# A change to a kernel

A Trainium2 kernel in raw Bass. Each change is traced through the code before it is run; then its result is given, and at the end why.

## The inputs

From the reference program:

~~~python
kernel_name = 'mk_adj_preln_d4_adj_r2_af1c97'
~~~

The reference program's inputs, by name, type and shape:

~~~text
x: float32 [1354, 256]
adj: float32 [1354, 1354]
L0_gnn_weight: float32 [256, 256]
L0_gnn_learnable_diag_1: float32 [256]
L0_gnn_bias: float32 [256]
L1_gnn_W_sa: float32 [256, 256]
L1_gnn_a_sa: float32 [1, 512]
L1_gnn_W_gcnb: float32 [256, 256]
L1_gnn_b_gcnb: float32 [256]
L1_gnn_Wa: float32 [1, 512]
L1_gnn_ba: float32 [1]
L1_gnn_Wb: float32 [1, 512]
L1_gnn_bb: float32 [1]
L2_gnn_W_stack: float32 [2, 256, 512]
L3_gnn_W1: float32 [256, 64]
L3_gnn_W2: float32 [64, 64]
L3_gnn_W3: float32 [256, 64]
L3_gnn_U1: float32 [2, 256, 256]
L3_gnn_U2: float32 [2, 256, 256]
L3_gnn_U3: float32 [2, 256, 256]
L3_gnn_gamma: float32 [256]
L3_gnn_beta: float32 [256]
~~~

## The kernel

This version passes the check below. Parts that the changes do not touch are left out, as marked.

~~~python
from contextlib import ExitStack
import concourse.bass as bass
from concourse import mybir
F32 = mybir.dt.float32
F32R = mybir.dt.float32r
U32 = mybir.dt.uint32
ALU = mybir.AluOpType
ACT = mybir.ActivationFunctionType
AX = mybir.AxisListType
P = 128
N = 1354
NT = -(-N // P)
NP = NT * P
D = 256
KB = D // P
BANK = 512
# ... lines 17 to 25 left out
COARSE_BITS = {"A0": 5, "A1": 8}
ACT_TILES = 4
# ... lines 28 to 33 stand in the diff
WPREP = {name: k + 1 for k, name in enumerate(["L0", "L1", "L1r", "L2a", "L2b", "L3s", "L3u", "L3q", "L3a"])}
NORM = {name: k + 1 for k, name in enumerate(["L0", "L1", "L2", "L3", "end"])}
def wait(eng, sem, value):
    if isinstance(value, int) and value <= 0:
        return
    eng.wait_ge(sem, value)
def pipeline(eng, *steps, peel=3, first=0, ring=2):
    def turn(t, place, static):
        for lag, step in steps:
# ... lines 43 to 54 left out
def later(step, first):
    def rest(t, place):
        if not isinstance(t, int) or t >= first:
            step(t, place)
    return rest
# ... lines 60 to 62 left out
def build(nc, x, adjT, w0, d0, b0, w_sa, a_sa, w_gc, b_gc, wa, ba, wb, bb, w_l2, w1, w2, w3, u1, u2, u3, gamma,
          beta, out):
    with ExitStack() as ctx:
        def sb(name, shape, dt=F32, at=ctx):
            return at.enter_context(nc.sbuf_tensor(name, shape, dt))
        def sem(name):
            return ctx.enter_context(nc.semaphore(name))
# ... lines 70 to 75 stand in the diff
        SL = sb("strip_lo_buf", [P, 2, NT, P], F32R)
        TMP = sb("tmp", [P, NP])
        WH = sb("w_hi_buf", [P, KB, 520], F32R)
        WL = sb("w_lo_buf", [P, KB, 520], F32R)
        W12 = sb("w12", [P, KB, 64])
        ident = sb("ident", [P, P])
        onezero = sb("onezero", [P, NT, 2])
# ... lines 83 to 93 left out
        den, rden, ra = (small[:, 15 + k, :] for k in range(3))
# ... lines 95 to 102 left out
        vab = sb("vab", [P, NT, 3])
        tab = sb("tab", [P, NT, 2])
        bab = sb("bab", [P, 2])
        d1 = sb("d1", [P, KB])
        hT_H = SH[:, 0, 0:KB * RT, :].rearrange("p (k r) i -> p k r i", k=KB)
        hT_L = SL[:, 0, 0:KB * RT, :].rearrange("p (k r) i -> p k r i", k=KB)
        rows_in = TMP[:, 0:RT * D].rearrange("p (r d) -> p r d", r=RT)
        raw = TMP[:, 0:KB * 520].rearrange("p (k n) -> p k n", k=KB)
        strip = TMP[:, :].rearrange("p (j i) -> p j i", j=NT)
        expt = [Y[:, :, :].rearrange("p t d -> p (t d)")[:, b * NP:(b + 1) * NP] for b in range(2)]
        l1_strip = [*expt, TMP[:, :]]
# ... lines 114 to 121 stand in the diff
                wlr = sb("w_left_right", [P, KB, 2], F32, s1)
                abc = sb("a_bcast", [P, 2 * D], F32, s1)
                bgc = sb("b_gcnb_bcast", [P, D], F32, s1)
                junk = sb("junk", [P, D], F32, s1)
                U1B = sb("u_rows_l1", [P, NT, D], F32, s1)
# ... lines 127 to 132 left out
            with ExitStack() as s3:
                G2H = sb("feat3_hi", [P, NT, D], F32R, s3)
                G2L = sb("feat3_lo", [P, NT, D], F32R, s3)
# ... lines 136 to 157 left out
        SC = ctx.enter_context(nc.psum_tensor("scores", [P, 3 * BANK], F32))
        TP = ctx.enter_context(nc.psum_tensor("turned_ps", [P, 3 * BANK], F32))
        OUT = [ctx.enter_context(nc.psum_tensor(f"out{b}", [P, BANK], F32)) for b in range(2)]
        pbank = [[SC[:, 0:BANK], SC[:, BANK:2 * BANK], SC[:, 2 * BANK:]],
                 [OUT[0][:, :], OUT[1][:, :], TP[:, 2 * BANK:]]]
# ... lines 163 to 165 left out
        ld_adj, ld_small, ld_l1, ld_w, ld_late, stored = (sem(n) for n in (
            "ld_adj", "ld_small", "ld_l1", "ld_w", "ld_late", "stored"))
        consts = sem("consts")
        raw_ready = sem("raw_ready")
        w_hi, w_lo = sem("w_hi"), sem("w_lo")
        w12_t, w12_c, w12_m, w12_d = (sem(n) for n in ("w12_t", "w12_c", "w12_m", "w12_d"))
# ... lines 172 to 176 left out
        projected = sem("projected")
        proj_hi, proj_read = sem("proj_hi"), sem("proj_read")
        strip_hi, strip_lo = sem("strip_hi"), sem("strip_lo")
        gathered, gather_read = sem("gathered"), sem("gather_read")
        q_staged, scored, maxed, exped = (sem(n) for n in ("q_staged", "scored", "maxed", "exped"))
        strip_turned, masked, kept = sem("strip_turned"), sem("masked"), sem("kept")
        z_summed, scored_z, e_raw = sem("z_summed"), sem("lrelu_made"), sem("e_raw")
        gate_in, gate_out = sem("gate_in"), sem("gate_out")
# ... lines 185 to 195 left out
        dve_mid, dve_tail, dve_seq = (sem(n) for n in ("dve_mid", "dve_tail", "dve_seq"))
# ... lines 197 to 200 left out
        def jrows(tile):
            return tile[:, 0:NP].rearrange("p (j i) -> p j i", j=NT)
# ... lines 203 to 214 left out
        def cols(t):
            return bass.ds(t * P, P)
        @block.sync
        def _(sp):
# ... lines 219 to 232 left out
            sp.dma_start(raw[:, :, D + 6:D + 6 + D], w_rows(w_sa)).then_inc(ld_w, 16)
            for c, (w, half) in enumerate([(wa, 0), (wb, 0), (wa, 1), (wb, 1)]):
                sp.dma_start(raw[:, :, D + c:D + c + 1],
                             w[0:1, half * D:(half + 1) * D].rearrange("a (k p) -> p k a", p=P),
                             allow_slow_non_contiguous=True).then_inc(ld_w, 16)
            sp.wait_ge(turned, PJ["L1"] + NT)
            sp.dma_start(raw[:, :, 0:64], w_rows(w1)).then_inc(ld_w, 16)
# ... lines 240 to 250 stand in the diff
            sp.wait_ge(w_lo, WPREP["L3s"])
            sp.dma_start(raw[:, :, 0:D], w_rows(u1[1])).then_inc(ld_w, 16)
            sp.dma_start(raw[:, :, D:2 * D], w_rows(u2[1])).then_inc(ld_w, 16)
            sp.wait_ge(gathered, GA["L3t"] + NT)
            sp.dma_start(raw[:, :, 128:192], w_rows(w3)).then_inc(ld_w, 16)
            sp.dma_start(gam[:, :], gamma.rearrange("(a n) -> a n", a=1).broadcast_to([P, D])).then_inc(ld_late, 16)
            sp.dma_start(bet[:, :], beta.rearrange("(a n) -> a n", a=1).broadcast_to([P, D])).then_inc(ld_late, 16)
# ... lines 258 to 267 left out
        LD = {}
# ... lines 269 to 274 left out
        def _(pool):
            pool.memset(ident[:, :], 0.0).then_inc(consts, 1)
            pool.memset(onezero[:, :, :], 0.0).then_inc(consts, 1)
# ... lines 278 to 280 left out
            pool.memset(onezero[:, :, 0:1], 1.0).then_inc(consts, 1)
            pool.memset(same_tile[:, :, 1:9], 1.0).then_inc(consts, 1)
# ... lines 283 to 293 stand in the diff
                def step(t, b):
                    wait(pool, scored, s0 + t - 1)
                    pool.tensor_copy(dst_hi(b), src_hi[:, 0:kb, cols(t)])
                    pool.tensor_copy(dst_lo(b), src_lo[:, 0:kb, cols(t)]).then_inc(q_staged, 1)
                return step
            def q_l2(s0):
# ... lines 300 to 323 stand in the diff
            ins.then_inc(adj_plus, 1)
            for name, pj in (("A0", "L3q"), ("A1", "L3a")):
                pool.wait_ge(proj_read, PJ[pj] + NT)
                pool.wait_ge(proj_hi, PJ[pj] + NT)
# ... lines 328 to 333 left out
        def _(act):
            def split_w(name, dst, src):
                act.wait_ge(raw_ready, WPREP[name])
                act.activation(dst, src, ACT.Copy).then_inc(w_hi, 1)
# ... lines 338 to 341 left out
            def stage_norm(p0):
                def step(t, r):
                    wait(act, turned, p0 + t - 3)
                    act.activation(rows_in[:, r:r + 1, :], X[:, bass.ds(t, 1), :], ACT.Relu,
                                   bias=nmr[:, bass.ds(t, 1)], scale=rstd[:, bass.ds(t, 1)]).then_inc(staged, 1)
                return step
            def stage_copy(p0, src):
                def step(t, r):
                    wait(act, turned, p0 + t - 3)
                    act.activation(rows_in[:, r:r + 1, :], src[:, bass.ds(t, 1), :], ACT.Copy).then_inc(staged, 1)
                return step
            def turn(p0):
                def step(t, r):
                    wait(act, turned, p0 + t + 1)
                    wait(act, projected, p0 + t - 2 - r % 2)
                    act.activation(hT_H[:, :, r, :], turned_bank(r % 2), ACT.Copy).then_inc(turn_hi, 1)
                return step
            def evac(p0, *parts):
                def step(t, r):
                    wait(act, projected, p0 + t + 1)
                    ins = None
                    for part in parts:
                        done = part(t, r)
                        ins = ins if done is None else done
                    ins.then_inc(proj_hi, 1)
                return step
            def project_rows(p0, stage, *parts, peel=7, before=()):
                pipeline(act, (2, turn(p0)), (0, stage), *before, (4, evac(p0, *parts)), peel=peel, ring=RT)
# ... lines 370 to 375 left out
            def copy_part(dst, bank, c0, n, scale=None):
                def part(t, r):
                    b = r % 2
                    if scale is None:
                        return act.activation(dst(t), pbank[b][bank][:, c0:c0 + n], ACT.Copy)
# ... lines 381 to 396 stand in the diff
                    wait(act, maxed, s0 + t + 1)
                    wait(act, strip_turned, s0 + t - 1)
                    act.activation(expt[b][:, 0:N], SC[:, 0:N], ACT.Exp, bias=nmax[:, bass.ds(t, 1)],
                                   accum_out=zsum[:, bass.ds(t, 1)]).then_inc(exped, 1)
                return step
            split_w("L0", WH[:, :, 0:2 * D], raw[:, :, 0:2 * D])
            for loaded in ld_x:
# ... lines 404 to 438 stand in the diff
            def norm_h(t, r=0):
                act.activation(H[:, bass.ds(t, 1), :], X[:, bass.ds(t, 1), :], ACT.Relu, bias=nmr[:, bass.ds(t, 1)],
                               scale=rstd[:, bass.ds(t, 1)]).then_inc(h_rows, 1)
            for name in ("L2a", "L2b"):
                if name == "L2b":
                    split_w("L2b", WH[:, :, 0:2 * D], raw[:, :, 0:2 * D])
                    act.wait_ge(gather_read, GA["L2a"] + NT)
                act.wait_ge(w_lo, WPREP[name])
                act.wait_ge(gathered, GA[name])
                project_rows(
                    PJ[name], stage_norm(PJ[name]) if name == "L2a" else stage_copy(PJ[name], H), copy_part(lambda t: FH[:, bass.ds(t, 1), 0:D], 0, 0, D),
                    turned_part(lambda c, n: TH[:, :, bass.ds(c, n)], 2),
# ... lines 451 to 474 stand in the diff
            project_rows(
                PJ["L3q"], stage_copy(PJ["L3q"], H), lambda t, r: act.activation(relu_sum[:, bass.ds(t, 1)], var[:, bass.ds(t, 1)], ACT.Copy),
                turned_part(lambda c, n: TQH[:, :, bass.ds(c, n)], 1))
            def exp_a(s0):
                def step(t, b):
                    wait(act, maxed, s0 + t + 1)
                    act.activation(E[:, bass.ds(t, 1), :], [SC, TP][b][:, 0:N], ACT.Exp, bias=nmax[:, bass.ds(t, 1)],
                                   accum_out=zsum[:, bass.ds(t, 1)]).then_inc(exped, 1)
                return step
            def coarse(name):
                out2 = UA[:, :, :].rearrange("p t d -> p (t d)")
                before = COARSE_BITS["A0"] if name == "A1" else 0
                with act.Fori(0, COARSE_BITS[name], 1) as i:
                    act.wait_ge(cand_ready, i + (before + 1))
                    for k in range(2 * ACT_TILES):
                        t = DVE_TILES + k // 2
                        if k >= 2:
                            act.wait_ge(act_step, i * (2 * ACT_TILES) + (before * 2 * ACT_TILES + k - 1))
# ... lines 493 to 508 stand in the diff
            project_rows(
                PJ["L3a"], stage_copy(PJ["L3a"], UA), copy_part(lambda t: H[:, bass.ds(t, 1), :], 0, D, D),
                turned_part(lambda c, n: TQH[:, :, bass.ds(c, n)], 1))
# ... lines 512 to 518 stand in the diff
            def last(t):
                act.activation(Y[:, bass.ds(t, 1), :], Y[:, bass.ds(t, 1), :], ACT.Identity,
                               bias=nmr[:, bass.ds(t, 1)], scale=rstd[:, bass.ds(t, 1)]).then_inc(fin_a, 1)
            each_tile(act, last)
        @block.tensor
        def _(pe):
# ... lines 525 to 549 left out
            def turned_blocks(t, r, wh, wl, blocks):
                ins = None
                for k in range(blocks):
                    _, n = turned_width(t, r)
                    if n:
                        bank = pbank[r // 2][1 + k // 2]
                        ins = rows_times_turned(r + 1 - n // P, r + 1, bank[:, (k % 2) * n:(k % 2 + 1) * n], wh, wl, k * P)
                return ins
            def project(p0, body):
                def step(t, r):
                    wait(pe, turn_lo, p0 + t + 1)
                    wait(pe, turn_hi, p0 + t + 1)
                    wait(pe, proj_read, p0 + t - 1)
                    wait(pe, proj_hi, p0 + t - 1)
                    body(t, r).then_inc(projected, 1)
# ... lines 565 to 575 stand in the diff
                                ins = pe.matmul(OUT[b][:, c0:c0 + n], left[:, b, j, :], right[:, j, 0:n],
# ... lines 577 to 586 stand in the diff
                return step
            def scores_l2(s0):
                def step(t, b):
                    wait(pe, q_staged, s0 + t + 1)
                    wait(pe, exped, s0 + t)
# ... lines 592 to 598 left out
            def turn_l2(s0, m0):
                def step(t, b):
                    wait(pe, exped, s0 + t + 1)
                    wait(pe, masked, m0 + t)
                    for j in range(NT):
                        ins = pe.transpose(TP[:, j * P:(j + 1) * P], expt[b][:, j * P:(j + 1) * P], ident[:, :])
                    ins.then_inc(strip_turned, 1)
                return step
            def scores_a(s0):
                def step(t, b):
                    wait(pe, q_staged, s0 + t + 1)
                    wait(pe, exped, s0 + t - 1)
                    for c, n in CHUNKS:
                        for m, (q, k2) in enumerate([(AQH, TQH), (AQL, TQH), (AQH, TQL)]):
                            ins = pe.matmul([SC, TP][b][:, c:c + n], q[:, b, :], k2[:, 1, c:c + n], start=(m == 0),
# ... lines 614 to 623 stand in the diff
                return step
            one = (0, FH, FL, D)
            pe.wait_ge(consts, 7)
            pe.wait_ge(w_lo, WPREP["L0"])
# ... lines 628 to 634 stand in the diff
                bank = pbank[r % 2]
                rows_times(r, bank[0][:, 0:D + 6], WH, WL, 0, D + 6)
# ... lines 637 to 639 left out
            pe.wait_ge(proj_read, PJ["L1"] + NT)
            pe.wait_ge(proj_hi, PJ["L1"] + NT)
            pe.wait_ge(raw_ready, WPREP["L1r"])
            pe.wait_ge(ld_w, LD["L1r"])
# ... lines 644 to 646 left out
            pe.wait_ge(w12_c, 1)
            for k in range(KB):
# ... lines 649 to 656 stand in the diff
                return ins if both is None else both
            for name in ("L2a", "L2b"):
                pe.wait_ge(w_lo, WPREP[name])
                pe.wait_ge(w12_d, 1)
                pe.wait_ge(gather_read, GA[name])
                pe.wait_ge(masked, MSK[name])
                if name != "L2a":
                    pe.wait_ge(exped, SCO[name])
# ... lines 665 to 673 stand in the diff
                rows_times(r, pbank[r % 2][0], WH, WL, 0, 2 * D)
                return rows_times(r, pbank[r % 2][1], VH, VL, 0, 2 * D)
# ... lines 676 to 682 stand in the diff
                ins = rows_times(r, pbank[r % 2][0], WH, WL, 0, 2 * D)
                both = turned_blocks(t, r, VQH, VQL, 2)
# ... lines 685 to 689 left out
            for name, pj in (("A0", "L3q"), ("A1", "L3a")):
                pe.wait_ge(proj_read, PJ[pj] + NT)
                pe.wait_ge(proj_hi, PJ[pj] + NT)
                pipeline(pe, (0, scores_a(SCO[name])))
                for k, (c0, c1) in enumerate([(0, 1), (1, 3)]):
# ... lines 695 to 701 stand in the diff
                    project_rows(PJ["L3a"], proj_l3a)
        @block.vector
        def _(dve):
            seq = [0]
            def then(ins):
                seq[0] += 1
                ins.then_inc(dve_seq, 1)
                dve.wait_ge(dve_seq, seq[0])
            base = {}
            def chain(s, per_tile):
                b0_ = base.get(id(s), 0)
                base[id(s)] = b0_ + NT * per_tile
                def link(t, k, ins):
                    ins.then_inc(s, 1)
                    dve.wait_ge(s, t * per_tile + (b0_ + k))
                return link
# ... lines 718 to 728 left out
            def split_w(name, dst, src, hi):
                dve.wait_ge(w_hi, WPREP[name])
                dve.tensor_tensor(dst, src, hi.bitcast(F32), ALU.subtract).then_inc(w_lo, 1)
            def turn(p0):
                def step(t, r):
                    wait(dve, turn_hi, p0 + t + 1)
                    wait(dve, projected, p0 + t - 2 - r % 2)
                    dve.tensor_tensor(hT_L[:, :, r, :], turned_bank(r % 2), hT_H[:, :, r, :].bitcast(F32),
                                      ALU.subtract).then_inc(turn_lo, 1)
# ... lines 738 to 742 left out
            def mark(s):
                tick().then_inc(s, 1)
            def evac(p0, body):
                def step(t, r):
                    wait(dve, projected, p0 + t + 1)
                    wait(dve, proj_hi, p0 + t + 1)
                    body(t, r).then_inc(proj_read, 1)
                return step
            def project_rows(p0, body, peel=7):
                pipeline(dve, (2, turn(p0)), (4, evac(p0, body)), peel=peel, ring=RT)
            def lo_of_turned(t, r, dst_lo, dst_hi, banks):
                ins = None
                for c, n, src, which in turned_products(t, r, banks):
                    ins = lo(dst_lo[:, which, bass.ds(c, n)], src, dst_hi[:, which, bass.ds(c, n)])
# ... lines 757 to 766 stand in the diff
                def step(t, b):
                    wait(dve, gathered, g0 + t + 1)
                    body(t, b).then_inc(gather_read, 1)
                return step
            one = lambda a, t: a[:, bass.ds(t, 1)]
            row = lambda a, t, n=D: a[:, bass.ds(t, 1), 0:n]
# ... lines 773 to 779 left out
            dve.wait_ge(ld_w, LD["L0"])
            for k in range(KB):
                ins = dve.tensor_scalar(raw[:, k, D:2 * D], raw[:, k, 0:D], d1[:, k:k + 1], None, ALU.mult)
            ins.then_inc(raw_ready, 1)
            split_w("L0", WL[:, :, 0:2 * D], raw[:, :, 0:2 * D], WH[:, :, 0:2 * D])
            norm_stats("L0")
# ... lines 786 to 799 stand in the diff
                for side in range(2):
                    then(dve.tensor_tensor_reduce(out=junk[:, :], in0=raw[:, k, D + 6:D + 6 + D],
                                                  in1=abc[:, side * D:(side + 1) * D], scale=1.0, scalar=0.0,
                                                  op0=ALU.mult, op1=ALU.add, accum_out=wlr[:, k, side:side + 1]))
            dve.tensor_copy(raw[:, :, D + 4:D + 5], wlr[:, :, 1:2])
# ... lines 805 to 818 stand in the diff
            then(dve.tensor_scalar(colsum, colsum, 1.0, 1e-12, ALU.add, ALU.max))
# ... lines 820 to 880 stand in the diff
            norm_stats("L2")
            for b in range(2):
# ... lines 883 to 885 left out
            for name in ("L2a", "L2b"):
# ... lines 887 to 897 left out
                def top(t, b):
                    wait(dve, scored, SCO[name] + t + 1)
# ... lines 900 to 907 stand in the diff
                    wait(dve, exped, SCO[name] + t + 1)
                    link2(t, 1, dve.reciprocal(one(rz, t), one(zsum, t)))
# ... lines 910 to 919 left out
            dve.wait_ge(gather_read, GA["L2b"] + NT)
            norm_stats("L3")
            dve.tensor_copy(FH[:, :, D:D + 2], onezero[:, :, :])
            dve.tensor_scalar(FL[:, :, D:D + 2], onezero[:, :, :], 0.0, None, ALU.mult)
# ... lines 924 to 930 stand in the diff
                then(lo(FL[:, t0:t1, 0:D], H[:, t0:t1, :], FH[:, t0:t1, 0:D]))
            mark(adj_plus)
            split_w("L3s", WL[:, :, 0:2 * D], raw[:, :, 0:2 * D], WH[:, :, 0:2 * D])
# ... lines 934 to 946 stand in the diff
                b = r % 2
# ... lines 948 to 956 left out
            dve.wait_ge(proj_read, PJ["L3s"] + NT)
            link_t3 = chain(dve_tail, 1)
            def read_l3t(t, b):
                link_t3(t, 1, dve.scalar_tensor_tensor(out=row(Y, t), in0=OUT[b][:, 0:D], scalar=one(rrow, t),
# ... lines 961 to 967 stand in the diff
            dve.memset(raw[:, :, 64:128], 0.0)
            dve.memset(raw[:, :, 192:256], 0.0).then_inc(raw_ready, 1)
# ... lines 970 to 975 left out
            for name in ("A0", "A1"):
# ... lines 977 to 986 left out
                def search(s, turns, base, own):
# ... lines 988 to 991 left out
                    def search_turn(i):
# ... lines 993 to 1004 left out
                        first = done[0]
# ... lines 1006 to 1221 left out
~~~

## The check

Each version is built for the chip and then run in the instruction-level simulator with its race detector on. The run must end, and the outputs must be finite and agree with the reference within bounds. A version can fail by a data race, a semaphore race, a deadlock, NaN or inf, wrong values, a read of memory that it has not written, or a refusal by the build. The simulator fills memory that was never written with NaN and refuses most reads of bytes that still belong to an earlier tile.

## Change 1, to the kernel above

~~~diff
--- before.py
+++ after.py
@@ -28,6 +28,9 @@
 DVE_TILES = NT - ACT_TILES
 PJ = {name: NT * k for k, name in enumerate(["L0", "L1", "L2a", "L2b", "L3s", "L3q", "L3a"])}
 GA = {name: NT * k for k, name in enumerate(["L0", "L1b", "L1a", "L2a", "L2b", "L3s", "L3t", "A0", "A1"])}
+STR = {name: NT * k for k, name in enumerate(["L2a", "L2b", "L3s", "L3t", "A0", "A1"])}
+GAL1A = [GA["L1b"] + 2 * t + 2 for t in range(NT)]
+GAL1B = [GA["L1b"] + 2 * t + 1 for t in range(NT)]
 SCO = {name: NT * k for k, name in enumerate(["L2a", "L2b", "A0", "A1"])}
 MSK = {name: NT * k for k, name in enumerate(["L1a", "L2a", "L2b"])}
 KEEP = {name: NT * k for k, name in enumerate(["A0", "A1"])}
@@ -70,6 +73,9 @@
         X = sb("x_rows", [P, NT, D])
         H = sb("h_rows", [P, NT, D])
         Y = sb("y_rows", [P, NT, D])
+        with ExitStack() as whole:
+            F1 = sb("feat1", [P, NT, D + 2], F32, whole)
+            F2 = sb("feat2", [P, NT, D + 2], F32, whole)
         FH = sb("feat_hi", [P, NT, D + 2], F32R)
         FL = sb("feat_lo", [P, NT, D + 2], F32R)
         SH = sb("strip_hi_buf", [P, 2, NT, P], F32R)
@@ -114,8 +120,6 @@
         with ExitStack() as scope:
             AT = sb("adj_t", [P, NT, NP], F32, scope)
             with ExitStack() as s1:
-                F2H = sb("feat2_hi", [P, NT, D + 2], F32R, s1)
-                F2L = sb("feat2_lo", [P, NT, D + 2], F32R, s1)
                 SLB = sb("s_left", [P, NP], F32, s1)
                 WrH = sb("w_left_hi", [P, KB, P], F32R, s1)
                 WrL = sb("w_left_lo", [P, KB, P], F32R, s1)
@@ -240,11 +244,11 @@
             sp.dma_start(raw[0:64, 0, 64:128], w2).then_inc(ld_w, 16)
             sp.wait_ge(w12_m, 1)
             sp.dma_start(raw[:, :, 0:2 * D], w_rows(w_l2[0])).then_inc(ld_w, 16)
-            sp.wait_ge(strip_lo, GA["L2a"] + NT)
-            sp.wait_ge(strip_hi, GA["L2a"] + NT)
+            sp.wait_ge(strip_lo, STR["L2a"] + NT)
+            sp.wait_ge(strip_hi, STR["L2a"] + NT)
             sp.dma_start(raw[:, :, 0:2 * D], w_rows(w_l2[1])).then_inc(ld_w, 16)
-            sp.wait_ge(strip_lo, GA["L2b"] + NT)
-            sp.wait_ge(strip_hi, GA["L2b"] + NT)
+            sp.wait_ge(strip_lo, STR["L2b"] + NT)
+            sp.wait_ge(strip_hi, STR["L2b"] + NT)
             sp.dma_start(raw[:, :, 0:D], w_rows(u1[0])).then_inc(ld_w, 16)
             sp.dma_start(raw[:, :, D:2 * D], w_rows(u2[0])).then_inc(ld_w, 16)
             sp.wait_ge(w_hi, WPREP["L3s"])
@@ -283,11 +287,11 @@
             pool.memset(same_tile[:, :, 0:1], 0.0).then_inc(consts, 1)
             pool.affine_select(out=real[:, :], in_=onezero[:, 0, 1:2], compare_op=ALU.is_ge, fill=1.0,
                                base=-(N - (NT - 1) * P), pattern=[[0, 1]], channel_multiplier=1).then_inc(consts, 1)
-            def lo_of_tmp(g0, src):
-                def step(t, b):
-                    wait(pool, strip_hi, g0 + t + 1)
-                    wait(pool, gathered, g0 + t - 1)
-                    pool.tensor_tensor(SL[:, b, :, :], jrows(src[t % 3 if len(src) == 3 else b]), SH[:, b, :, :].bitcast(F32),
+            def lo_of_tmp(name, src):
+                def step(t, b):
+                    wait(pool, strip_hi, STR[name] + t + 1)
+                    wait(pool, gathered, GA[name] + t - 1)
+                    pool.tensor_tensor(SL[:, b, :, :], jrows(src[b]), SH[:, b, :, :].bitcast(F32),
                                        ALU.subtract).then_inc(strip_lo, 1)
                 return step
             def stage_q(s0, kb, src_hi, src_lo, dst_hi, dst_lo):
@@ -300,24 +304,10 @@
                 return stage_q(s0, KB, TH, TL, lambda b: QH[:, b, :, :], lambda b: QL[:, b, :, :])
             def q_a(s0):
                 return stage_q(s0, 1, TQH, TQL, lambda b: AQH[:, b:b + 1, :], lambda b: AQL[:, b:b + 1, :])
-            pool.wait_ge(projected, PJ["L1"] + NT)
-            def sum_z(t, b):
-                if t >= 3:
-                    pool.wait_ge(strip_hi, GA["L1a"] + t - 2)
-                    pool.wait_ge(strip_lo, GA["L1a"] + t - 2)
-                if t == 2:
-                    pool.wait_ge(w_hi, WPREP["L2a"])
-                    pool.wait_ge(w_lo, WPREP["L2a"])
-                pool.tensor_tensor(
-                    jrows(l1_strip[t % 3]), SLB[:, cols(t)].rearrange("p (a i) -> p a i", a=1).broadcast_to([P, NT, P]),
-                    vab[:, :, 2:3].broadcast_to([P, NT, P]), ALU.add).then_inc(z_summed, 1)
-            pool.wait_ge(proj_read, PJ["L1"] + NT)
-            pool.wait_ge(proj_hi, PJ["L1"] + NT)
-            pipeline(pool, (0, sum_z), (2, lo_of_tmp(GA["L1a"], l1_strip)), peel=NT)
             for name in ("L2a", "L2b"):
                 pool.wait_ge(proj_read, PJ[name] + NT)
                 pool.wait_ge(proj_hi, PJ[name] + NT)
-                pipeline(pool, (0, q_l2(SCO[name])), (2, lo_of_tmp(GA[name], [TMP, TMP])))
+                pipeline(pool, (0, q_l2(SCO[name])), (2, lo_of_tmp(name, [TMP, TMP])))
             pool.wait_ge(masked, MSK["L2b"] + NT)
             for t in range(NT):
                 ins = pool.tensor_tensor(AT[:, t, t * P:(t + 1) * P], AT[:, t, t * P:(t + 1) * P], ident[:, :], ALU.add)
@@ -381,16 +371,16 @@
                     return act.activation(dst(t), pbank[b][bank][:, c0:c0 + n], ACT.Copy,
                                           scale=scale[:, bass.ds(t, 1)])
                 return part
-            def hi_of_adj(g0):
-                def step(t, b):
-                    wait(act, gathered, g0 + t - 1)
+            def hi_of_adj(name):
+                def step(t, b):
+                    wait(act, gathered, GA[name] + t - 1)
                     act.activation(SH[:, b, :, :], AT[:, :, cols(t)], ACT.Copy).then_inc(strip_hi, 1)
                 return step
-            def hi_of_tmp(g0, m0, src):
-                def step(t, b):
-                    wait(act, masked, m0 + t + 1)
-                    wait(act, gathered, g0 + t - 1)
-                    act.activation(SH[:, b, :, :], jrows(src[t % 3 if len(src) == 3 else b]), ACT.Copy).then_inc(strip_hi, 1)
+            def hi_of_tmp(name, src):
+                def step(t, b):
+                    wait(act, masked, MSK[name] + t + 1)
+                    wait(act, gathered, GA[name] + t - 1)
+                    act.activation(SH[:, b, :, :], jrows(src[b]), ACT.Copy).then_inc(strip_hi, 1)
                 return step
             def exp_l2(s0):
                 def step(t, b):
@@ -404,35 +394,43 @@
                 act.wait_ge(loaded, 16)
             root("L0")
             act.wait_ge(w_lo, WPREP["L0"])
-            project_rows(PJ["L0"], stage_norm(PJ["L0"]), copy_part(lambda t: FH[:, bass.ds(t, 1), 0:D], 0, D, D))
+            project_rows(PJ["L0"], stage_norm(PJ["L0"]), copy_part(lambda t: F1[:, bass.ds(t, 1), 0:D], 0, D, D))
             act.wait_ge(projected, PJ["L0"] + NT)
-            act.wait_ge(ld_adj, 16 * NT)
-            for t in range(2):
-                hi_of_adj(GA["L0"])(t, t)
             split_w("L1", WH[:, :, 0:D + 6 + D], raw[:, :, 0:D + 6 + D])
             act.activation(WrH[:, :, :], wlr[:, :, 0:1].broadcast_to([P, KB, P]), ACT.Copy).then_inc(w_hi, 1)
-            act.activation(F2H[:, :, D:D + 2], onezero[:, :, :], ACT.Copy)
-            pipeline(act, (0, hi_of_adj(GA["L0"])), first=2)
+            act.activation(F2[:, :, D:D + 2], onezero[:, :, :], ACT.Copy)
             act.wait_ge(gathered, GA["L0"] + NT)
             root("L1")
             act.wait_ge(w_lo, WPREP["L1r"])
             project_rows(
-                PJ["L1"], stage_norm(PJ["L1"]), copy_part(lambda t: FH[:, bass.ds(t, 1), 0:D + 2], 0, 0, D + 2),
-                copy_part(lambda t: F2H[:, bass.ds(t, 1), 0:D], 1, 0, D),
+                PJ["L1"], stage_norm(PJ["L1"]), copy_part(lambda t: F1[:, bass.ds(t, 1), 0:D + 2], 0, 0, D + 2),
                 copy_part(lambda t: SLB[:, cols(t)], 2, 0, P))
             act.wait_ge(projected, PJ["L1"] + NT)
-            pipeline(act, (0, hi_of_adj(GA["L1b"])))
-            def exp_l1(t, b):
-                wait(act, scored_z, t + 1)
+            act.wait_ge(proj_read, PJ["L1"] + NT)
+            def z_l1(t):
+                if t >= 3:
+                    act.wait_ge(gathered, GAL1A[t - 3])
+                z = jrows(l1_strip[t % 3])
+                for j in range(NT):
+                    ins = act.activation(z[:, j, :], SLB[:, cols(t)], ACT.Identity, bias=vab[:, j, 2:3])
+                ins.then_inc(z_summed, 1)
+            def exp_l1(t):
+                act.wait_ge(scored_z, t + 1)
                 act.activation(l1_strip[t % 3], l1_strip[t % 3], ACT.Exp, scale=-1.0).then_inc(e_raw, 1)
-            for t in range(2):
-                exp_l1(t, t)
+            def gate_l1(t):
+                act.wait_ge(gate_in, t + 1)
+                act.activation(tab[:, t, :], tab[:, t, :], ACT.Exp, scale=-1.0).then_inc(gate_out, 1)
+            z_l1(0)
+            for t in range(NT):
+                if t + 1 < NT:
+                    z_l1(t + 1)
+                exp_l1(t)
+                if t >= 1:
+                    gate_l1(t - 1)
+            gate_l1(NT - 1)
             split_w("L2a", WH[:, :, 0:2 * D], raw[:, :, 0:2 * D])
-            act.wait_ge(gate_in, 1)
-            act.activation(tab[:, :, :], tab[:, :, :], ACT.Sigmoid).then_inc(gate_out, 1)
-            pipeline(act, (0, later(exp_l1, 2)), (1, hi_of_tmp(GA["L1a"], MSK["L1a"], l1_strip)), peel=NT)
             for t0, t1 in PIECES:
-                act.wait_ge(gather_read, GA["L1a"] + t1)
+                act.wait_ge(gather_read, GAL1A[t1 - 1])
                 act.activation(U1B[:, t0:t1, :], U1B[:, t0:t1, :], ACT.Sigmoid).then_inc(sig_out, 1)
             root("L2")
             act.wait_ge(x_l1, 1)
@@ -451,24 +449,24 @@
                     before=[(1, norm_h)] if name == "L2a" else [])
                 act.wait_ge(pads, 1)
                 act.wait_ge(projected, PJ[name] + NT)
-                pipeline(act, (0, exp_l2(SCO[name])), (1, hi_of_tmp(GA[name], MSK[name], [TMP, TMP])))
+                pipeline(act, (0, exp_l2(SCO[name])), (1, hi_of_tmp(name, [TMP, TMP])))
             act.wait_ge(gathered, GA["L2b"] + NT)
             act.wait_ge(adj_plus, 1)
             for t in range(2):
-                hi_of_adj(GA["L3s"])(t, t)
+                hi_of_adj("L3s")(t, t)
             root("L3")
             each_tile(act, norm_h)
             split_w("L3s", WH[:, :, 0:2 * D], raw[:, :, 0:2 * D])
-            pipeline(act, (0, hi_of_adj(GA["L3s"])), first=2)
+            pipeline(act, (0, hi_of_adj("L3s")), first=2)
             split_w("L3u", VH[:, :, :], raw[:, :, 0:2 * D])
             act.wait_ge(gather_read, GA["L3s"] + NT)
-            act.wait_ge(gate_in, 2)
+            act.wait_ge(gate_in, NT + 1)
             act.wait_ge(w_lo, WPREP["L3u"])
             project_rows(
                 PJ["L3s"], stage_copy(PJ["L3s"], UG), copy_part(lambda t: FH[:, bass.ds(t, 1), 0:D], 1, 0, D, rrow),
                 copy_part(lambda t: G2H[:, bass.ds(t, 1), :], 1, D, D, rcol))
             act.wait_ge(projected, PJ["L3s"] + NT)
-            pipeline(act, (0, hi_of_adj(GA["L3t"])))
+            pipeline(act, (0, hi_of_adj("L3t")))
             split_w("L3q", VQH[:, :, :], raw[:, :, 0:D])
             act.wait_ge(gather_read, GA["L3t"] + NT)
             act.wait_ge(w_lo, WPREP["L3q"])
@@ -493,16 +491,16 @@
                         act.activation(out2[:, (k % 2) * N:(k % 2 + 1) * N], E[:, t, :],
                                        [ACT.Relu, ACT.Sign][k % 2], bias=nudged[:, t:t + 1],
                                        accum_out=[relu_sum, sign_sum][k % 2][:, t:t + 1]).then_inc(act_step, 1)
-            def strip_of_turned(g0, s0):
-                def step(t, b):
-                    wait(act, strip_turned, s0 + t + 1)
-                    wait(act, gathered, g0 + t - 1)
+            def strip_of_turned(name):
+                def step(t, b):
+                    wait(act, strip_turned, SCO[name] + t + 1)
+                    wait(act, gathered, GA[name] + t - 1)
                     act.activation(KT[:, b, :, :], turned_a[b], ACT.Copy).then_inc(strip_hi, 1)
                 return step
             pipeline(act, (0, exp_a(SCO["A0"])))
             coarse("A0")
             act.wait_ge(projected, PJ["L3q"] + NT)
-            pipeline(act, (0, strip_of_turned(GA["A0"], SCO["A0"])))
+            pipeline(act, (0, strip_of_turned("A0")))
             split_w("L3a", WH[:, :, 0:2 * D], raw[:, :, 0:2 * D])
             act.wait_ge(gather_read, GA["A0"] + NT)
             act.wait_ge(w_lo, WPREP["L3a"])
@@ -512,7 +510,7 @@
             pipeline(act, (0, exp_a(SCO["A1"])))
             coarse("A1")
             act.wait_ge(projected, PJ["L3a"] + NT)
-            pipeline(act, (0, strip_of_turned(GA["A1"], SCO["A1"])))
+            pipeline(act, (0, strip_of_turned("A1")))
             act.wait_ge(var_ready, NORM["end"])
             act.activation(std[:, :], var[:, :], ACT.Sqrt).then_inc(std_ready, 1)
             act.wait_ge(norm_ready, NORM["end"])
@@ -565,11 +563,11 @@
                 return step
             def project_rows(p0, body, peel=7):
                 pipeline(pe, (1, turn(p0)), (3, project(p0, body)), peel=peel, ring=RT)
-            def gather(g0, *groups):
-                def step(t, b):
-                    wait(pe, strip_hi, g0 + t + 1)
-                    wait(pe, strip_lo, g0 + t + 1)
-                    wait(pe, gather_read, g0 + t - 1)
+            def gather(name, *groups):
+                def step(t, b):
+                    wait(pe, strip_hi, STR[name] + t + 1)
+                    wait(pe, strip_lo, STR[name] + t + 1)
+                    wait(pe, gather_read, GA[name] + t - 1)
                     for c0, fh, fl, n in groups:
                         for m, (left, right) in enumerate([(SH, fh), (SL, fh), (SH, fl)]):
                             for j in range(NT):
@@ -577,10 +575,30 @@
                                                 start=(m == 0 and j == 0), stop=(m == 2 and j == NT - 1))
                     ins.then_inc(gathered, 1)
                 return step
-            def gather_whole(g0):
-                def step(t, b):
-                    wait(pe, strip_hi, g0 + t + 1)
-                    wait(pe, gather_read, g0 + t - 1)
+            def gather_adj(bank, features, t, n):
+                for j in range(NT):
+                    ins = pe.matmul(bank[:, 0:n], AT[:, j, cols(t)], features[:, j, 0:n], start=(j == 0),
+                                    stop=(j == NT - 1))
+                ins.then_inc(gathered, 1)
+            def gather_l0(t, b):
+                wait(pe, gather_read, GA["L0"] + t - 1)
+                gather_adj(OUT[b], F1, t, D)
+            def gather_l1b(t):
+                if t >= 1:
+                    pe.wait_ge(gather_read, GAL1B[t - 1])
+                gather_adj(OUT[0], F1, t, D + 2)
+            def gather_l1a(t):
+                pe.wait_ge(masked, t + 1)
+                if t >= 1:
+                    pe.wait_ge(gather_read, GAL1A[t - 1])
+                for j in range(NT):
+                    ins = pe.matmul(OUT[1][:, 0:D + 1], jrows(l1_strip[t % 3])[:, j, :], F2[:, j, 0:D + 1],
+                                    start=(j == 0), stop=(j == NT - 1))
+                ins.then_inc(gathered, 1)
+            def gather_whole(name):
+                def step(t, b):
+                    wait(pe, strip_hi, STR[name] + t + 1)
+                    wait(pe, gather_read, GA[name] + t - 1)
                     for j in range(NT):
                         ins = pe.matmul(OUT[b][:, 0:D], KT[:, b, j, :], H[:, j, :], start=(j == 0), stop=(j == NT - 1))
                     ins.then_inc(gathered, 1)
@@ -614,10 +632,10 @@
                                             stop=(m == 2))
                     ins.then_inc(scored, 1)
                 return step
-            def turn_a(s0, k0, g0):
-                def step(t, b):
-                    wait(pe, kept, k0 + t + 1)
-                    wait(pe, strip_hi, g0 + t - 1)
+            def turn_a(name):
+                def step(t, b):
+                    wait(pe, kept, KEEP[name] + t + 1)
+                    wait(pe, strip_hi, STR[name] + t - 1)
                     for j in range(NT):
                         ins = pe.transpose(turned_a[b][:, j, :], kept_t[b][:, j * P:(j + 1) * P], ident[:, :])
                     ins.then_inc(strip_turned, 1)
@@ -628,7 +646,8 @@
             project_rows(PJ["L0"], lambda t, r: rows_times(r, pbank[r % 2][0], WH, WL, 0, 2 * D))
             pe.wait_ge(proj_read, PJ["L0"] + NT)
             pe.wait_ge(proj_hi, PJ["L0"] + NT)
-            pipeline(pe, (0, gather(GA["L0"], one)))
+            pe.wait_ge(ld_adj, 16 * NT)
+            pipeline(pe, (0, gather_l0), peel=NT)
             pe.wait_ge(w_lo, WPREP["L1r"])
             pe.wait_ge(gather_read, GA["L0"] + NT)
             def proj_l1(t, r):
@@ -649,8 +668,9 @@
                 ins = pe.matmul(TP[:, BANK + k * 64:BANK + (k + 1) * 64], raw[0:64, 1, 128 + k * P:128 + (k + 1) * P],
                                 raw[0:64, 0, 64:128], start=True, stop=True)
             ins.then_inc(w12_m, 1)
-            pipeline(pe, (0, gather(GA["L1b"], (0, FH, FL, D + 2))))
-            pipeline(pe, (0, gather(GA["L1a"], (0, F2H, F2L, D + 2))))
+            for t in range(NT):
+                gather_l1b(t)
+                gather_l1a(t)
             def proj_l2(t, r):
                 ins = rows_times(r, pbank[r % 2][0][:, 0:D], WH, WL, 0, D)
                 both = turned_blocks(t, r, WH, WL, 4)
@@ -665,9 +685,9 @@
                 project_rows(PJ[name], proj_l2)
                 pe.wait_ge(proj_read, PJ[name] + NT)
                 pe.wait_ge(proj_hi, PJ[name] + NT)
-                pipeline(pe, (0, scores_l2(SCO[name])), (1, turn_l2(SCO[name], MSK[name])), (2, gather(GA[name], one)))
+                pipeline(pe, (0, scores_l2(SCO[name])), (1, turn_l2(SCO[name], MSK[name])), (2, gather(name, one)))
             pe.wait_ge(adj_plus, 2)
-            pipeline(pe, (0, gather(GA["L3s"], (0, FH, FL, D + 2))))
+            pipeline(pe, (0, gather("L3s", (0, FH, FL, D + 2))))
             pe.wait_ge(w_lo, WPREP["L3u"])
             pe.wait_ge(gather_read, GA["L3s"] + NT)
             def proj_l3s(t, r):
@@ -676,7 +696,7 @@
             project_rows(PJ["L3s"], proj_l3s)
             pe.wait_ge(proj_read, PJ["L3s"] + NT)
             pe.wait_ge(proj_hi, PJ["L3s"] + NT)
-            pipeline(pe, (0, gather(GA["L3t"], one, (D, G2H, G2L, D))))
+            pipeline(pe, (0, gather("L3t", one, (D, G2H, G2L, D))))
             pe.wait_ge(w_lo, WPREP["L3q"])
             pe.wait_ge(gather_read, GA["L3t"] + NT)
             def proj_l3a(t, r):
@@ -695,7 +715,7 @@
                     pe.wait_ge(flag_ready, 2 * (name == "A1") + k + 1)
                     pe.matmul(OUT[0][0:1, c0:c1], onezero[:, 0, 0:1], flags[:, c0:c1], start=True,
                               stop=True).then_inc(flag_sum, 1)
-                pipeline(pe, (0, turn_a(SCO[name], KEEP[name], GA[name])), (1, gather_whole(GA[name])))
+                pipeline(pe, (0, turn_a(name)), (1, gather_whole(name)))
                 if name == "A0":
                     pe.wait_ge(w_lo, WPREP["L3a"])
                     pe.wait_ge(gather_read, GA["A0"] + NT)
@@ -757,10 +777,10 @@
                 return ins
             def lo(dst, src, hi):
                 return dve.tensor_tensor(dst, src, hi.bitcast(F32), ALU.subtract)
-            def lo_of_adj(g0):
-                def step(t, b):
-                    wait(dve, strip_hi, g0 + t + 1)
-                    wait(dve, gathered, g0 + t - 1)
+            def lo_of_adj(name):
+                def step(t, b):
+                    wait(dve, strip_hi, STR[name] + t + 1)
+                    wait(dve, gathered, GA[name] + t - 1)
                     lo(SL[:, b, :, :], AT[:, :, cols(t)], SH[:, b, :, :]).then_inc(strip_lo, 1)
                 return step
             def read(g0, body):
@@ -786,14 +806,10 @@
             link0 = chain(dve_tail, 1)
             def evac_l0(t, r):
                 b = r % 2
-                lo(row(FL, t), pbank[b][0][:, D:2 * D], row(FH, t))
                 link0(t, 1, dve.tensor_tensor(row(X, t), row(X, t), pbank[b][0][:, 0:D], ALU.add))
                 return dve.tensor_tensor(row(X, t), row(X, t), bcast[:, :], ALU.add)
             project_rows(PJ["L0"], evac_l0)
             dve.wait_ge(proj_read, PJ["L0"] + NT)
-            dve.wait_ge(ld_adj, 16 * NT)
-            for t in range(2):
-                lo_of_adj(GA["L0"])(t, t)
             dve.wait_ge(ld_w, LD["L1"])
             dve.wait_ge(ld_l1, 16 * 4)
             for k in range(KB):
@@ -805,14 +821,14 @@
             dve.memset(raw[:, :, D + 5:D + 6], 0.0).then_inc(raw_ready, 2)
             split_w("L1", WL[:, :, 0:D + 6 + D], raw[:, :, 0:D + 6 + D], WH[:, :, 0:D + 6 + D])
             split_w("L1r", WrL[:, :, :], wlr[:, :, 0:1].broadcast_to([P, KB, P]), WrH[:, :, :])
-            dve.tensor_scalar(F2L[:, :, D:D + 2], onezero[:, :, :], 0.0, None, ALU.mult)
             link_x0 = chain(dve_mid, 1)
             def read_l0(t, b):
                 link_x0(t, 1, dve.tensor_tensor(row(X, t), row(X, t), OUT[b][:, 0:D], ALU.subtract))
                 return stat(t, X)
             def sum_column(t, b):
                 dve.tensor_reduce(one(colsum, t), AT[:, bass.ds(t, 1), :], AX.X, ALU.add).then_inc(col_sums, 1)
-            pipeline(dve, (0, later(lo_of_adj(GA["L0"]), 2)), (1, read(GA["L0"], read_l0)), (0, sum_column))
+            dve.wait_ge(ld_adj, 16 * NT)
+            pipeline(dve, (0, sum_column), (0, read(GA["L0"], read_l0)))
             dve.wait_ge(gather_read, GA["L0"] + NT)
             norm_stats("L1")
             dve.wait_ge(col_sums, NT)
@@ -820,61 +836,64 @@
             then(dve.reciprocal(rcol, colsum))
             def evac_l1(t, r):
                 b = r % 2
-                lo(row(FL, t, D + 2), pbank[b][0][:, 0:D + 2], row(FH, t, D + 2))
-                lo(row(F2L, t), pbank[b][1][:, 0:D], row(F2H, t))
+                dve.tensor_copy(row(F2, t), pbank[b][1][:, 0:D])
                 return dve.tensor_copy(vab[:, bass.ds(t, 1), :], pbank[b][0][:, D + 2:D + 5])
             project_rows(PJ["L1"], evac_l1)
             dve.wait_ge(w12_t, 1)
             dve.tensor_copy(raw[0:64, 1, 128:128 + D], TP[0:64, 0:D]).then_inc(w12_c, 1)
             dve.wait_ge(w12_m, 1)
             dve.tensor_copy(W12[:, :, :], TP[:, BANK:BANK + 128].rearrange("p (k n) -> p k n", k=KB)).then_inc(w12_d, 1)
-            def z_l1(t, b):
-                wait(dve, z_summed, t + 1)
+            dve.wait_ge(proj_read, PJ["L1"] + NT)
+            dve.wait_ge(proj_hi, PJ["L1"] + NT)
+            for c in range(2):
+                ins = dve.tensor_scalar(vab[:, :, c:c + 1], vab[:, :, c:c + 1], bab[:, c:c + 1], None, ALU.add)
+            then(ins)
+            def lrelu_l1(t):
+                dve.wait_ge(z_summed, t + 1)
                 z = l1_strip[t % 3]
                 dve.scalar_tensor_tensor(out=z, in0=z, scalar=SLOPE, in1=z, op0=ALU.mult,
                                          op1=ALU.max).then_inc(scored_z, 1)
-            def z_early(t, b):
-                if isinstance(t, int) and t in (1, NT - 1):
-                    k = (1, NT - 1).index(t)
-                    z_l1(k, k)
-            def read_l1b(t, b):
-                dve.tensor_copy(tab[:, bass.ds(t, 1), :], OUT[b][:, D:D + 2])
-                return dve.tensor_tensor(row(U1B, t), OUT[b][:, 0:D], bgc[:, :], ALU.add)
-            pipeline(dve, (0, lo_of_adj(GA["L1b"])), (1, read(GA["L1b"], read_l1b)), (1, z_early))
-            dve.wait_ge(gather_read, GA["L1b"] + NT)
-            then(dve.tensor_tensor(tab[:, :, :], tab[:, :, :], vab[:, :, 0:2], ALU.add))
-            for c in range(2):
-                ins = dve.tensor_scalar(tab[:, :, c:c + 1], tab[:, :, c:c + 1], bab[:, c:c + 1], None, ALU.add)
-            ins.then_inc(gate_in, 1)
-            dve.wait_ge(ld_w, LD["L2a"])
-            mark(raw_ready)
-            split_w("L2a", WL[:, :, 0:2 * D], raw[:, :, 0:2 * D], WH[:, :, 0:2 * D])
-            dve.wait_ge(w_lo, WPREP["L2a"])
-            dve.wait_ge(gate_out, 1)
-            link_t = chain(dve_tail, 4)
-            def mask_l1(t, b):
-                wait(dve, e_raw, t + 1)
+            def mask_l1(t):
+                dve.wait_ge(e_raw, t + 1)
                 e = jrows(l1_strip[t % 3])
                 dve.scalar_tensor_tensor(out=e, in0=AT[:, :, cols(t)], scalar=0.0, in1=e, op0=ALU.not_equal,
                                          op1=ALU.mult).then_inc(masked, 1)
-            def read_l1a(t, b):
-                link_t(t, 1, dve.tensor_scalar(one(den, t), OUT[b][:, D:D + 1], 1e-5, None, ALU.add))
-                link_t(t, 2, dve.reciprocal(one(rden, t), one(den, t)))
-                link_t(t, 3, dve.tensor_tensor(one(ra, t), one(rden, t), tab[:, bass.ds(t, 1), 0], ALU.mult))
-                link_t(t, 4, dve.tensor_scalar(row(U1B, t), row(U1B, t), tab[:, bass.ds(t, 1), 1], None, ALU.mult))
-                return dve.scalar_tensor_tensor(out=row(U1B, t), in0=OUT[b][:, 0:D], scalar=one(ra, t), in1=row(U1B, t),
-                                                op0=ALU.mult, op1=ALU.add)
+            def read_l1b(t):
+                dve.wait_ge(gathered, GAL1B[t])
+                dve.tensor_tensor(tab[:, t, :], OUT[0][:, D:D + 2], vab[:, t, 0:2], ALU.add).then_inc(gate_in, 1)
+                dve.tensor_tensor(U1B[:, t, :], OUT[0][:, 0:D], bgc[:, :], ALU.add).then_inc(gather_read, 1)
+            link_t = chain(dve_tail, 5)
+            def read_l1a(t):
+                dve.wait_ge(gate_out, t + 1)
+                dve.tensor_scalar(tab[:, t, :], tab[:, t, :], 1.0, None, ALU.add).then_inc(dve_tail, 1)
+                dve.wait_ge(gathered, GAL1A[t])
+                link_t(t, 2, dve.tensor_scalar(den[:, t:t + 1], OUT[1][:, D:D + 1], 1e-5, None, ALU.add))
+                dve.tensor_tensor(den[:, t:t + 1], den[:, t:t + 1], tab[:, t, 0:1], ALU.mult).then_inc(dve_tail, 1)
+                link_t(t, 4, dve.reciprocal(tab[:, t, 1:2], tab[:, t, 1:2]))
+                dve.reciprocal(ra[:, t:t + 1], den[:, t:t + 1])
+                link_t(t, 5, dve.tensor_scalar(U1B[:, t, :], U1B[:, t, :], tab[:, t, 1:2], None, ALU.mult))
+                dve.scalar_tensor_tensor(out=U1B[:, t, :], in0=OUT[1][:, 0:D], scalar=ra[:, t:t + 1],
+                                         in1=U1B[:, t, :], op0=ALU.mult, op1=ALU.add).then_inc(gather_read, 1)
             def add_piece(k):
                 t0, t1 = PIECES[k]
                 dve.wait_ge(sig_out, k + 1)
                 then(dve.tensor_tensor(X[:, t0:t1, :], X[:, t0:t1, :], U1B[:, t0:t1, :], ALU.add))
                 for t in range(t0, t1):
                     stat(t, X)
-            def add_early(t, b):
-                if t >= NT - 2:
-                    add_piece(t - (NT - 2))
-            pipeline(dve, (1, mask_l1), (0, later(z_l1, 2)), (3, read(GA["L1a"], read_l1a)),
-                     (3, add_early), peel=NT)
+            lrelu_l1(0)
+            for t in range(NT):
+                if t + 1 < NT:
+                    lrelu_l1(t + 1)
+                mask_l1(t)
+                if t >= 1:
+                    read_l1a(t - 1)
+                read_l1b(t)
+            dve.wait_ge(ld_w, LD["L2a"])
+            mark(raw_ready)
+            split_w("L2a", WL[:, :, 0:2 * D], raw[:, :, 0:2 * D], WH[:, :, 0:2 * D])
+            read_l1a(NT - 1)
+            add_piece(0)
+            add_piece(1)
             add_piece(2)
             mark(dve_done)
             dve.wait_ge(dve_done, 1)
@@ -900,8 +919,8 @@
                     dve.tensor_reduce(one(nmax, t), SC[:, 0:N], AX.X, ALU.max, negate=True).then_inc(maxed, 1)
                 def mask(t, b):
                     wait(dve, strip_turned, SCO[name] + t + 1)
-                    wait(dve, strip_hi, GA[name] + t)
-                    wait(dve, strip_lo, GA[name] + t)
+                    wait(dve, strip_hi, STR[name] + t)
+                    wait(dve, strip_lo, STR[name] + t)
                     dve.tensor_tensor(strip, TPS, AT[:, :, cols(t)], ALU.mult).then_inc(masked, 1)
                 link2 = chain(dve_tail, 4 if last else 2)
                 def read_l2(t, b):
@@ -924,7 +943,7 @@
             dve.wait_ge(ld_w, LD["L3s"])
             mark(raw_ready)
             for t in range(2):
-                lo_of_adj(GA["L3s"])(t, t)
+                lo_of_adj("L3s")(t, t)
             for t0, t1 in PIECES:
                 dve.wait_ge(h_rows, NT + t1)
                 then(dve.tensor_copy(FH[:, t0:t1, 0:D], H[:, t0:t1, :]))
@@ -934,13 +953,13 @@
             def read_l3s(t, b):
                 dve.tensor_copy(one(rowsum, t), OUT[b][:, D:D + 1])
                 return dve.tensor_copy(row(UG, t), OUT[b][:, 0:D])
-            pipeline(dve, (0, later(lo_of_adj(GA["L3s"]), 2)), (1, read(GA["L3s"], read_l3s)))
+            pipeline(dve, (0, later(lo_of_adj("L3s"), 2)), (1, read(GA["L3s"], read_l3s)))
             dve.wait_ge(ld_w, LD["L3u"])
             mark(raw_ready)
             dve.wait_ge(gather_read, GA["L3s"] + NT)
             then(dve.tensor_scalar(rowsum, rowsum, 1e-12, None, ALU.max))
             dve.reciprocal(rrow, rowsum).then_inc(gate_in, 1)
-            dve.wait_ge(gate_in, 2)
+            dve.wait_ge(gate_in, NT + 1)
             split_w("L3u", VL[:, :, :], raw[:, :, 0:2 * D], VH[:, :, :])
             link_s = chain(dve_tail, 1)
             def evac_l3s(t, r):
@@ -961,7 +980,7 @@
                                                        in1=row(Y, t), op0=ALU.mult, op1=ALU.add))
                 return dve.scalar_tensor_tensor(out=row(Y, t), in0=OUT[b][:, D:2 * D], scalar=one(rcol, t),
                                                 in1=row(Y, t), op0=ALU.mult, op1=ALU.add)
-            pipeline(dve, (0, lo_of_adj(GA["L3t"])), (1, read(GA["L3t"], read_l3t)))
+            pipeline(dve, (0, lo_of_adj("L3t")), (1, read(GA["L3t"], read_l3t)))
             dve.wait_ge(gather_read, GA["L3t"] + NT)
             dve.wait_ge(ld_w, LD["L3q"])
             dve.tensor_copy(raw[:, :, 0:64], W12[:, :, :])
~~~

### Trace

**Step 1. Inventory, in diff order.**
- Constants: new `STR`, `GAL1A`, `GAL1B`. They split the strip counts from the gather counts.
- Allocation: `F1`, `F2` in a scope `whole` that closes before `FH`, `FL`. `F2H`, `F2L` leave `s1`.
- sync: two wait pairs use `STR`. The `raw` loads stay as they are.
- pool: `lo_of_tmp` is renumbered, and `sum_z` is removed with its waits on `projected`, `strip_hi`, `strip_lo`, `w_hi`, `w_lo`, `proj_read`, `proj_hi`.
- scalar: hi strips for L0 and L1 go. New `z_l1` and `gate_l1` and the changed `exp_l1` work on `l1_strip`, `SLB`, `vab`, `tab`. `split_w("L2a")` moves behind that loop, and `gate_in` for L3 becomes `NT + 1`.
- tensor: fp32 `gather_adj`, `gather_l0`, `gather_l1b` (OUT[0]) and `gather_l1a` (OUT[1]). The `ld_adj` wait is new.
- vector: lo strips for L0 and L1 go. `evac_l0`, `evac_l1`, `lrelu_l1`, `mask_l1`, `read_l1b`, `read_l1a` are new or changed, and the L2a split moves late.

**Step 2. Do the counts agree?** NT = 11, NP = 1408. `GA["L1b"]` = 11, so `GAL1B` = 12, 14, ..., 32 and `GAL1A` = 13, 15, ..., 33. PE issues b0, a0, b1, a1, ..., b10, a10, raising `gathered` to 12, 13, ..., 33. DVE reads b0, then at t = 1 a0 and b1, and after the loop a10, so `gather_read` follows the same order. L2a starts at 33 = `GA["L2a"]`. The first `strip_hi` and `strip_lo` increments now belong to L2a, and `STR["L2a"]` = 0. L3s and L3t follow at 22 and 33, A0 and A1 at 44 and 55. `gate_in` gets 11 increments from `read_l1b` and one from `rrow`, hence 12. These agree.

**Step 3. Do F1 and F2 collide with FH and FL?** Each is 11 * 258 * 4 = 11352 bytes, the same as `FH` and `FL`, so the pairs overlay. `F1` is rewritten for L1 after `act.wait_ge(gathered, GA["L0"] + NT)`. The next writer of `FH` on ACT waits for `act.wait_ge(gathered, GA[name])` = 33. `FL` is next written by DVE after `read_l1a(10)`, which waited for `gathered` 33. `F2` columns D and D+1 come from `onezero` on ACT. Rows come from `evac_l1`, and PE waits on `proj_read` and `proj_hi` for L1 before the gathers. Every byte read has a writer.

**Step 4. Operands and PSUM.** The `gather_adj` operands are both F32 in SBUF, and 258 columns fit one 2 KiB bank. `z_l1` has a [P, 1] bias from `vab`. `read_l1b` and `read_l1a` take one PSUM input each. Bank OUT[0] is rewritten only after `gather_read` reaches `GAL1B[t - 1]`, OUT[1] after `GAL1A[t - 1]`. No bank is open to two engines.

**Step 5. Can the L1 loops lock?** ACT: z0; t = 0: z1, exp0; t = 1: z2, exp1, gate0. DVE: lrelu0; lrelu1, mask0, b0; lrelu2, mask1, a0, b1. exp0 needs lrelu0, which needs z0. mask0 needs exp0. gate0 needs b0, and a0 needs gate0. At a middle trip, t = 5, ACT runs z6, waiting for `GAL1A[3]`. PE reaches that after mask3 and the read a2, which DVE did in trip 3. The last trip has no z, and gate10 follows b10. No cycle.

**Step 6. The DVE chain in `read_l1a`.** The increments on `dve_tail` are 1 to 5 per tile. The wait for 2 also covers the `tab` addition, and the wait for 4 covers the product into `den` before `ra` reads it. `ra` has no increment of its own, but the `U1B` multiply stands between it and its use, and that multiply is waited for. The wait for 5, on that multiply, also covers the earlier reciprocal into `ra`, so this closes.

**Step 7. What did the removed waits protect?** `sum_z` carried, at t == 2, `pool.wait_ge(w_hi, WPREP["L2a"])` and `pool.wait_ge(w_lo, WPREP["L2a"])`. The strip of turn 2 is `l1_strip[2]` = `TMP[:, :]`, columns 0 to 1407. `raw` is `TMP[:, 0:KB * 520]`, columns 0 to 1039 of the same tensor. Neither definition is in the diff. The question is who uses `raw` while strip 2 is live.

SP runs `sp.wait_ge(w12_m, 1)` and then `sp.dma_start(raw[:, :, 0:2 * D], w_rows(w_l2[0]))`. That writes TMP columns 0 to 511 and 520 to 1031.

The new `z_l1(2)` has `if t >= 3` false, so it waits for nothing itself. Before it, ACT has passed `projected` and `proj_read` for L1 and `scored_z` >= 1 through exp0. `scored_z` = 1 comes from DVE after `dve.wait_ge(w12_m, 1)`, so PE's reads of `raw` for W12 are finished. That same `w12_m` only starts the load. Its completion is seen through `ld_w`, and DVE's `dve.wait_ge(ld_w, LD["L2a"])` now stands after the loop, behind `read_l1b(10)`. On ACT the matching `raw_ready` wait is inside `split_w("L2a", ...)`, also after the loop.

So no chain leads from the DMA's completion to `z_l1(2)`, and none from the strip's use to the DMA's issue. The Trainium skill's DMA page makes the full completion increment the sign that data has landed. ACT writes `TMP[:, j * 128 ...]` for j = 0 to 8 over bytes the DMA writes. lrelu2, exp2, mask2 and PE's read in `gather_l1a(2)` touch them too.

**Step 8. Would the result survive a lucky order?** If the load lands first, z2, z5 and z8 overwrite the weights, and the late split takes strip data for L2a. If it lands later, strip 2 is corrupted. Values are wrong either way, but the unordered write pair is met earlier.

**Step 9. Remaining places.** `w_l2[1]` waits for both strip counts of L2a, after which `raw` is free. Pool's first waits on other engines now concern L2a. `s1` shrinks, so space is no concern. `vab` columns 0 and 1 are changed by DVE while ACT reads column 2, on different bytes.

**Step 10. Weighing.** Counts, banks, overlays and loops close. The overlap of `raw` with `l1_strip[2]` does not, and it holds on every schedule, because no wait on `ld_w` for L2a comes before the first write of that strip and the DMA's issue waits for no use of it. The forecast is a data race between the `w_l2[0]` load and ACT's `z_l1(2)`; the wrong L2a weights would come behind it.

Verdict before the run: it fails with a data race (chance of passing: 3 in 100).

### Result

The version failed with a data race.

~~~text
RaceCondition: Single-core race (core 0)
WRITE(tmp) without proper synchronization with prior op WRITE(tmp) that updates ld_w to 160, but this WRITE only waited on ld_w >= 144. The prior op is SDMA packets on HWDGE queue of SP (qSPDynamicHW) engines 0,1,2,3,4,5,6,7,8,9,10,11,12,13,14,15 (#29 on engine 0).
Prior Instruction I-84 :  SP DMACopy wait:S[w12_m]>=1 out=[dt.float32@tmp_set:[[1408, 128], [520, 2], [1, 512]]] in=[dt.float32@in_L2_gnn_W_stack_set:[[512, 128], [65536, 2], [1, 512]]] queue=qSPDynamicHW mode=Copy oob_is_err=True cce_op=AluOpType.bypass single_packet=False ant_dge_precooked=True  update:S[ld_w]+=16
Current Instruction I-575 : ACT Activation out=[dt.float32@tmp_set:[[1408, 128], [1, 128]]] in=[dt.float32@s_left_set+256:[[1408, 128], [1, 128]], dt.float32@vab_set+2:[[33, 128], [1, 1]], 1, 0] func=ActivationFunctionType.Identity 
~~~

## Trying a fix

Step 7 found this fault: I-84 is SP's `w_l2[0]` load into `tmp`, raising `ld_w` to 160, and I-575 is ACT's z write there, knowing only 144. Issuing the load after `l1_strip[2]`'s last use, turn 8 (`gathered` 29), orders both while leaving the late split alone.

~~~diff
--- before.py
+++ after.py
@@ -244,4 +244,5 @@
             sp.dma_start(raw[0:64, 0, 64:128], w2).then_inc(ld_w, 16)
             sp.wait_ge(w12_m, 1)
+            sp.wait_ge(gathered, GAL1A[NT // 3 * 3 - 1])
             sp.dma_start(raw[:, :, 0:2 * D], w_rows(w_l2[0])).then_inc(ld_w, 16)
             sp.wait_ge(strip_lo, STR["L2a"] + NT)
~~~

`GAL1A[8]` is 29. PE raises it after `masked` 9, behind mask8, exp8, lrelu8 and z8, so every use of strip 2 precedes the load. Turns 9 and 10 use the strips in Y. DVE waits for `ld_w` only after its loop, and PE needs no L2a weights to reach 29, so no cycle appears. No count or space changes. The main risk is a later fault hidden by this early stop, possibly in lines left out. Chance of passing: 84 in 100.

The patched version passed the check.

The run confirms the repaired order in the simulator; the patched version was not run on a chip. It cures the fault by keeping the load out of `raw` until strip 8 is read, and gives up any overlap of that load with turns 0 to 8. The forecast's "DVE waits for `ld_w` only after its loop" is false as written: DVE waits for `LD["L0"]` and `LD["L1"]` before it. Its wait for `LD["L2a"]`, the one that needs the delayed load, does come after it.

## Why change 1 failed

The rule is in the message, and the Trainium skill's DMA page agrees: data has landed only at the full increment. The passing kernel wrote strip 2 from Pool, behind `pool.wait_ge(w_hi, WPREP["L2a"])` and the same wait on `w_lo`: load landed and split finished. The change deleted both. A chip could be harmed: weights or strips can be overwritten (not run).

The trace in hindsight. The forecast was right. Step 7 decided it, and the run bears it out.

Step 8 is false in "Values are wrong either way" and in "If it lands later, strip 2 is corrupted". `TMP` holds strips 2, 5 and 8. A load that landed after PE's last read of strip 8 and before the L2a split would leave both right, which is the order that the patched version enforces; one landing between two strips would spare strip 2. Wrong values are possible, while the missing order is certain, and that is what was reported.

The counts of step 2 and the loop order of step 5 hold when recomputed. Step 3's overlay of `F1`, `F2` on `FH`, `FL` and its left-out L2 evacuation lines rest on unprinted code; the patched version's pass supports them in the simulator only.

To carry over. When a loop moves to another engine and its old waits are deleted, list every other view of each buffer it writes, and check that any DMA into those bytes is issued only after the use before it is done, and has completed, with its data read, before the write that follows it.
